# A change to a kernel

A Trainium2 kernel in Tile for eight cores. Each change is traced through the code before it is run; then its result is given, and at the end why.

## The reference

~~~python
import numpy as np
import jax
import jax.numpy as jnp
def _softmax(x, axis=-1):
    return jax.nn.softmax(x, axis=axis)
def _gelu(x):
    return jax.nn.gelu(x, approximate=True)
def _silu(x):
    return jax.nn.silu(x)
def _sigmoid(x):
    return jax.nn.sigmoid(x)
def _layernorm(x, axis=-1, eps=1e-05):
    m = jnp.mean(x, axis=axis, keepdims=True)
    v = jnp.var(x, axis=axis, keepdims=True)
    return (x - m) / jnp.sqrt(v + eps)
def _scatter_add(tgt, idx, src, axis=0):
    return tgt.at[idx].add(src)
def _segment_sum(src, seg, n):
    return jax.ops.segment_sum(src, seg, n)
kernel_name = 'mk_adj_ffn_d1_adj_r2_e09bed'
def setup_float32(seed: int=0):
    np.random.seed(seed)
    _w = jnp.asarray
    def _rec_inputs():
        import jax
        import jax.numpy as jnp
        _gk = jax.random.key(0)
        x = -0.0002928 + 1 * jax.random.normal(jax.random.fold_in(_gk, 1), (128, 128, 256), jnp.float32)
        _a = jax.random.bernoulli(jax.random.fold_in(_gk, 2), 0.0625, (128, 128))
        _a = jnp.logical_or(_a, jnp.swapaxes(_a, -1, -2))
        _a = jnp.logical_or(_a, jnp.eye(128, dtype=bool))
        _af = _a.astype(jnp.float32)
        adj = _af
        return (x, adj)
    x, adj = _rec_inputs()
    def _L0_gnn_setup():
        import jax, jax.numpy as jnp
        import numpy as np
        B, N, D, H = (4, 1024, 256, 8)
        HD = D // H
        key = jax.random.key(0)
        ks = jax.random.split(key, 10)
        x = jax.random.normal(ks[0], (B, N, D), dtype=jnp.float32)
        adj = (jax.random.uniform(ks[1], (N, N)) < 0.1).astype(jnp.float32)
        s = 1.0 / np.sqrt(D)
        Wq = jax.random.normal(ks[2], (D, D), dtype=jnp.float32) * s
        Wk = jax.random.normal(ks[3], (D, D), dtype=jnp.float32) * s
        Wv = jax.random.normal(ks[4], (D, D), dtype=jnp.float32) * s
        Wo = jax.random.normal(ks[5], (D, D), dtype=jnp.float32) * s
        bq = jnp.zeros((D,), jnp.float32)
        bk = jnp.zeros((D,), jnp.float32)
        bv = jnp.zeros((D,), jnp.float32)
        bo = jnp.zeros((D,), jnp.float32)
        return {'x': x, 'adj': adj, 'Wq': Wq, 'bq': bq, 'Wk': Wk, 'bk': bk, 'Wv': Wv, 'bv': bv, 'Wo': Wo, 'bo': bo}
    _L0_gnn_all = _L0_gnn_setup()
    _L0_gnn_in = {k: v for k, v in _L0_gnn_all.items() if k in ('Wq', 'bq', 'Wk', 'bk', 'Wv', 'bv', 'Wo', 'bo')}
    del _L0_gnn_all
    def _L0_ffn_setup():
        import jax, jax.numpy as jnp
        import numpy as np
        NUM_EXPERTS = 8
        TOP_K = 2
        key = jax.random.key(0)
        ks = jax.random.split(key, 5)
        B, N, E, H, X = (8, 1024, 256, 384, NUM_EXPERTS)
        s_in = 0.02
        return {'x': jax.random.normal(ks[0], (B, N, E), dtype=jnp.float32), 'Wg': jax.random.normal(ks[1], (E, X), dtype=jnp.float32) * s_in, 'bg': jnp.zeros((X,), dtype=jnp.float32), 'W1': jax.random.normal(ks[2], (X, E, H), dtype=jnp.float32) * (1.0 / np.sqrt(E)), 'b1': jnp.zeros((X, H), dtype=jnp.float32), 'W2': jax.random.normal(ks[3], (X, H, E), dtype=jnp.float32) * (1.0 / np.sqrt(H)), 'b2': jnp.zeros((X, E), dtype=jnp.float32)}
    _L0_ffn_all = _L0_ffn_setup()
    _L0_ffn_in = {k: v for k, v in _L0_ffn_all.items() if k in ('Wg', 'bg', 'W1', 'b1', 'W2', 'b2')}
    del _L0_ffn_all
    return {'x': x, 'adj': adj, 'L0_gnn_Wq': _L0_gnn_in['Wq'], 'L0_gnn_bq': _L0_gnn_in['bq'], 'L0_gnn_Wk': _L0_gnn_in['Wk'], 'L0_gnn_bk': _L0_gnn_in['bk'], 'L0_gnn_Wv': _L0_gnn_in['Wv'], 'L0_gnn_bv': _L0_gnn_in['bv'], 'L0_gnn_Wo': _L0_gnn_in['Wo'], 'L0_gnn_bo': _L0_gnn_in['bo'], 'L0_ffn_Wg': _L0_ffn_in['Wg'], 'L0_ffn_bg': _L0_ffn_in['bg'], 'L0_ffn_W1': _L0_ffn_in['W1'], 'L0_ffn_b1': _L0_ffn_in['b1'], 'L0_ffn_W2': _L0_ffn_in['W2'], 'L0_ffn_b2': _L0_ffn_in['b2']}
def reference_float32(x, adj, L0_gnn_Wq, L0_gnn_bq, L0_gnn_Wk, L0_gnn_bk, L0_gnn_Wv, L0_gnn_bv, L0_gnn_Wo, L0_gnn_bo, L0_ffn_Wg, L0_ffn_bg, L0_ffn_W1, L0_ffn_b1, L0_ffn_W2, L0_ffn_b2):
    import jax
    import jax.numpy as jnp
    def _L0_gnn_ref(x, adj, Wq, bq, Wk, bk, Wv, bv, Wo, bo):
        import jax, jax.numpy as jnp
        import numpy as np
        B, N, D, H = (4, 1024, 256, 8)
        HD = D // H
        b, n, d = x.shape
        q = (x @ Wq + bq).reshape(b, n, H, HD)
        k = (x @ Wk + bk).reshape(b, n, H, HD)
        v = (x @ Wv + bv).reshape(b, n, H, HD)
        scores = jnp.einsum('bqhd,bkhd->bhqk', q, k) / jnp.sqrt(jnp.float32(HD))
        scores = scores + (1.0 - adj)[None, None, :, :] * -1000000000.0
        attn = jax.nn.softmax(scores, axis=-1)
        out = jnp.einsum('bhqk,bkhd->bqhd', attn, v).reshape(b, n, d)
        return out @ Wo + bo
    def _L0_ffn_ref(x, Wg, bg, W1, b1, W2, b2):
        import jax, jax.numpy as jnp
        import numpy as np
        NUM_EXPERTS = 8
        TOP_K = 2
        scores = jnp.einsum('bne,ex->bnx', x, Wg) + bg
        topk_vals, topk_idx = jax.lax.top_k(scores, TOP_K)
        gates = jax.nn.softmax(topk_vals, axis=-1)
        h = jnp.einsum('bne,xeh->bnxh', x, W1) + b1
        h = jax.nn.gelu(h, approximate=False)
        expert_out = jnp.einsum('bnxh,xhe->bnxe', h, W2) + b2
        onehot = jax.nn.one_hot(topk_idx, NUM_EXPERTS, dtype=x.dtype)
        combine = jnp.einsum('bnk,bnkx->bnx', gates, onehot)
        out = jnp.einsum('bnx,bnxe->bne', combine, expert_out)
        return out
    x = x + _L0_gnn_ref(_layernorm(x, axis=-1), adj, L0_gnn_Wq, L0_gnn_bq, L0_gnn_Wk, L0_gnn_bk, L0_gnn_Wv, L0_gnn_bv, L0_gnn_Wo, L0_gnn_bo)
    x = x + _L0_ffn_ref(_layernorm(x, axis=-1), L0_ffn_Wg, L0_ffn_bg, L0_ffn_W1, L0_ffn_b1, L0_ffn_W2, L0_ffn_b2)
    return x
_drawn_inputs = setup_float32
def setup_float32(seed=0):
    import zlib
    import numpy as np
    out = dict(_drawn_inputs(seed))
    spreads = {'L0_gnn_bq': (0.0, 0.1),
     'L0_gnn_bk': (0.0, 0.1),
     'L0_gnn_bv': (0.0, 0.1),
     'L0_gnn_bo': (0.0, 0.1),
     'L0_ffn_bg': (0.0, 0.1),
     'L0_ffn_b1': (0.0, 0.1),
     'L0_ffn_b2': (0.0, 0.1)}
    factors = {}
    for name, (base, spread) in spreads.items():
        noise = np.random.default_rng([zlib.crc32(name.encode()), seed]).standard_normal(out[name].shape)
        drawn = base * np.exp(spread * noise) if base else spread * noise
        out[name] = jnp.asarray(drawn.astype(out[name].dtype))
    for name, factor in factors.items():
        out[name] = (out[name] * factor).astype(out[name].dtype)
    return out
def setup_inputs():
    return {k: jnp.asarray(v).astype(jnp.bfloat16) for k, v in setup_float32(0).items()}
def reference(**inputs):
    out = reference_float32(**{k: v.astype(jnp.float32) for k, v in inputs.items()})
    return jax.tree.map(lambda v: v.astype(jnp.bfloat16), out)
~~~

## The kernel

This version passes the check below. Lines that stand in the diff are not repeated here, as marked.

~~~python
# ... lines 1 to 14 stand in the diff
    import contextlib
    nc = tc.nc
# ... lines 17 to 72 stand in the diff
        bo_f = cst.tile([128, D], HF, name="bo_f")
        nc.gpsimd.memset(bo_f[:], 0.0)
# ... lines 75 to 93 stand in the diff
            for j in range(n):
                nc.vector.bn_stats(out=stt[:, j, :], in_=src(j))
                nc.vector.bn_aggr(out=mv[:, j, :], in_=stt[:, j, :])
            rs = wk.tile([128, n], F32, name="rs" + nm)
            ve = wk.tile([128, n], F32, name="ve" + nm)
# ... lines 99 to 226 stand in the diff
                cc.remote_dma_broadcast_einops(dst[:], ob[:], remote_sem=recv, repeat="R p j f -> S p R j f")
                cc.wait_inc(recv, 16, acquire=[dst[:]])
# ... lines 229 to 231 stand in the diff
~~~

## The check

Each version is built for the chip and then run in the instruction-level simulator with its race detector on. The run must end, and the outputs must be finite and agree with the reference within bounds. A version can fail by a data race, a semaphore race, a deadlock, NaN or inf, wrong values, a read of memory that it has not written, or a refusal by the build. The simulator fills memory that was never written with NaN and refuses most reads of bytes that still belong to an earlier tile. Tile gives a tile its slot at its first write; tiles of one tag take their slots in the order in which the code first writes them, while other ready work may be reordered; a deadlock over slots is found when the kernel is built. The race detector takes semaphore waits and drains, with what follows from them, as order. Queue order serves between TensorE's matmuls and transposes, except in the row-tile case below; on another engine it does not order a compute instruction's write after an earlier compute instruction's read, whatever the distance. It also counts as data races, when nothing orders them, two engines on one PSUM bank and 32-partition quadrant, reads included; two matmuls from different row tiles of one tiling mode into one bank and quadrant; and two Pool instructions in which different Q7 cores both read or both write the same 16 partitions, the cores being counted from each operand's start partition. A wait on an engine's compute instruction covers its earlier compute instructions. Most reads of SBUF or PSUM bytes last written under another tensor's name are refused, padding included.

## Change 1, to the kernel above

~~~diff
--- before.py
+++ after.py
@@ -1,14 +1,23 @@
 import numpy as np
+import concourse.bass as bass
 from concourse import mybir
 BF = mybir.dt.bfloat16
 HF = mybir.dt.float16
 F32 = mybir.dt.float32
+I32 = mybir.dt.int32
+U32 = mybir.dt.uint32
 ALU = mybir.AluOpType
 AF = mybir.ActivationFunctionType
 AX = mybir.AxisListType
 NB, D, NE, HID = 16, 256, 8, 384
 SCALE = float(1.0 / np.sqrt(32.0))
-DEN_SCALE = 2.0 ** -40
+DEN_SCALE = 2.0 ** -14
+NSEG = 2
+TPS = NB // NSEG
+CAP = TPS * 128
+BS = 256
+NBLK = (2 * CAP - NE) // BS + NE
+ROWS = NE * CAP + BS
 def input_shard_spec():
     return {"x": (("core_a", "core_b", "hbm"), None, None)}
 def kernel(tc, ins, outs):
@@ -17,56 +26,62 @@
     out = outs[0]
     g = lambda n: ins["L0_" + n]
     with contextlib.ExitStack() as st:
+        st.enter_context(nc.allow_low_precision(reason="integer-valued indices and counts"))
         cst = st.enter_context(tc.sbuf_pool(name="cst", bufs=1))
         wk = st.enter_context(tc.sbuf_pool(name="wk", bufs=2))
+        fk = st.enter_context(tc.sbuf_pool(name="fk", bufs=3))
         pt = st.enter_context(tc.psum_pool(name="pt", bufs=1))
-        pm = st.enter_context(tc.psum_pool(name="pm", bufs=3))
-        psc = st.enter_context(tc.psum_pool(name="psc", bufs=1))
+        pm = st.enter_context(tc.psum_pool(name="pm", bufs=7))
         x_sb = cst.tile([128, NB, D], BF, name="x_sb")
         wq = cst.tile([128, 2, D], BF, name="wq")
         wkk = cst.tile([128, 2, D], BF, name="wkk")
         wv = cst.tile([128, 2, D], BF, name="wv")
         wo = cst.tile([128, 2, D], BF, name="wo")
         wg = cst.tile([128, 2, NE], BF, name="wg")
-        w1 = cst.tile([128, NE, 2, HID], BF, name="w1")
-        w2 = cst.tile([128, NE, 3, D], BF, name="w2")
+        w1 = cst.tile([128, NE * 2 * HID], BF, name="w1")
+        w2 = cst.tile([128, NE * 3 * D], BF, name="w2")
         adj = cst.tile([128, 128], BF, name="adj")
-        brow = cst.tile([48, 128], BF, name="brow")
+        brow = cst.tile([8, 128], BF, name="brow")
+        b1r = cst.tile([NE, HID], BF, name="b1r")
+        b2r = cst.tile([NE, D], BF, name="b2r")
         bo_row = cst.tile([1, D], BF, name="bo_row")
         bg_row = cst.tile([128, NE], BF, name="bg_row")
         xr = ins["x"].rearrange("b t d -> t b d")
-        nc.sync.dma_start(out=x_sb[:, 0:4, :], in_=xr[:, 0:4, :])
+        nc.sync.dma_start(out=x_sb[:, 0:2, :], in_=xr[:, 0:2, :])
         nc.scalar.dma_start(out=wq[:], in_=g("gnn_Wq").rearrange("(c p) n -> p c n", p=128))
+        nc.sync.dma_start(out=x_sb[:, 2:4, :], in_=xr[:, 2:4, :])
         nc.scalar.dma_start(out=wkk[:], in_=g("gnn_Wk").rearrange("(c p) n -> p c n", p=128))
-        nc.scalar.dma_start(out=adj[:], in_=ins["adj"][:, :])
-        nc.sync.dma_start(out=wv[:], in_=g("gnn_Wv").rearrange("(c p) n -> p c n", p=128))
         nc.sync.dma_start(out=brow[0:2, :], in_=g("gnn_bq").rearrange("(c p) -> c p", p=128))
         nc.sync.dma_start(out=brow[2:4, :], in_=g("gnn_bk").rearrange("(c p) -> c p", p=128))
         nc.sync.dma_start(out=brow[4:6, :], in_=g("gnn_bv").rearrange("(c p) -> c p", p=128))
-        nc.sync.dma_start(out=brow[6:30, :], in_=g("ffn_b1").rearrange("e (c p) -> (e c) p", p=128))
-        nc.sync.dma_start(out=brow[30:46, :], in_=g("ffn_b2").rearrange("e (c p) -> (e c) p", p=128))
+        nc.scalar.dma_start(out=adj[:], in_=ins["adj"][:, :])
+        nc.scalar.dma_start(out=wv[:], in_=g("gnn_Wv").rearrange("(c p) n -> p c n", p=128))
         nc.scalar.dma_start(out=wo[:], in_=g("gnn_Wo").rearrange("(c p) n -> p c n", p=128))
         nc.sync.dma_start(out=bo_row[:], in_=g("gnn_bo").rearrange("(o n) -> o n", o=1))
         nc.sync.dma_start(out=wg[:], in_=g("ffn_Wg").rearrange("(c p) n -> p c n", p=128))
         nc.gpsimd.dma_start(out=bg_row[:], in_=g("ffn_bg").rearrange("(o n) -> o n", o=1).to_broadcast([128, NE]))
-        for k in range(1, 4):
+        nc.sync.dma_start(out=x_sb[:, 4:8, :], in_=xr[:, 4:8, :])
+        nc.sync.dma_start(out=b2r[:], in_=g("ffn_b2")[:, :])
+        nc.sync.dma_start(out=b1r[:], in_=g("ffn_b1")[:, :])
+        for k in range(2, 4):
             nc.sync.dma_start(out=x_sb[:, 4 * k:4 * k + 4, :], in_=xr[:, 4 * k:4 * k + 4, :])
-        for k in range(2):
-            nc.scalar.dma_start(out=w1[:, 4 * k:4 * k + 4], in_=g("ffn_W1")[4 * k:4 * k + 4].rearrange("e (c p) n -> p e c n", p=128))
-            nc.sync.dma_start(out=w2[:, 4 * k:4 * k + 4], in_=g("ffn_W2")[4 * k:4 * k + 4].rearrange("e (c p) n -> p e c n", p=128))
+        zt = cst.tile([128, 22 * D], HF, name="zt")
+        nc.vector.memset(zt[:].bitcast(F32), 0.0)
+        xg = [nc.dram_tensor(f"xg{s}", (ROWS, D), HF) for s in range(NSEG)]
+        yg = [nc.dram_tensor(f"yg{s}", (NBLK * BS, D), HF) for s in range(NSEG)]
+        zin = zt[:].unsqueeze(1).to_broadcast([128, 3, 22 * D])
+        nc.sync.dma_start(out=xg[0][:, :].rearrange("(p a r) d -> p a (r d)", p=128, a=3), in_=zin)
+        nc.sync.dma_start(out=w1[:].rearrange("p (e c n) -> p e c n", e=NE, c=2), in_=g("ffn_W1").rearrange("e (c p) n -> p e c n", p=128))
+        nc.sync.dma_start(out=w2[:].rearrange("p (e c n) -> p e c n", e=NE, c=3), in_=g("ffn_W2").rearrange("e (c p) n -> p e c n", p=128))
+        nc.sync.dma_start(out=xg[1][:, :].rearrange("(p a r) d -> p a (r d)", p=128, a=3), in_=zin)
         idh = cst.tile([128, 128], HF, name="idh")
         idb = cst.tile([128, 128], BF, name="idb")
         nc.gpsimd.memset(idb[:], 1.0)
         nc.gpsimd.affine_select(out=idb[:], in_=idb[:], pattern=[[-1, 128]], compare_op=ALU.is_equal,
                                 fill=0.0, base=0, channel_multiplier=1)
         nc.vector.tensor_copy(idh[:], idb[:])
-        b2z = cst.tile([128, NE, D], BF, name="b2z")
-        nc.gpsimd.memset(b2z[:], 0.0)
-        nc.scalar.dma_start(out=b2z[0:1], in_=g("ffn_b2").rearrange("(o e) n -> o e n", o=1))
         mhalf = cst.tile([128, 4], F32, name="mhalf")
         nc.gpsimd.memset(mhalf[:], -0.5)
-        ones_c = cst.tile([128, 32], BF, name="ones_c")
-        nc.gpsimd.memset(ones_c[:], DEN_SCALE)
         row1 = cst.tile([128, 128], HF, name="row1")
         nc.gpsimd.memset(row1[:], 0.0)
         nc.gpsimd.memset(row1[0:1, :], 1.0)
@@ -75,19 +90,46 @@
         mb = cst.tile([128, 128], BF, name="mb")
         big = 1e9 / SCALE
         nc.vector.tensor_scalar(out=mb[:], in0=adj[:], scalar1=big, scalar2=-big, op0=ALU.mult, op1=ALU.add)
-        bT = cst.tile([128, 48], F32, name="bT")
+        ones_h = cst.tile([128, 128], HF, name="ones_h")
+        nc.gpsimd.memset(ones_h[:], 1.0)
+        tri = cst.tile([128, 128], HF, name="tri")
+        nc.gpsimd.affine_select(out=tri[:], in_=ones_h[:], pattern=[[1, 128]], compare_op=ALU.is_gt,
+                                fill=0.0, base=0, channel_multiplier=-1)
+        iota_e = cst.tile([128, NE], F32, name="iota_e")
+        iota_i = cst.tile([128, 64], I32, name="iota_i")
+        nc.gpsimd.iota(iota_i[:, 0:NE], pattern=[[1, NE]], base=0, channel_multiplier=0)
+        nc.vector.tensor_copy(iota_e[:], iota_i[:, 0:NE])
+        iota_b = cst.tile([128, NBLK], F32, name="iota_b")
+        nc.gpsimd.iota(iota_i[:, 8:8 + NBLK], pattern=[[1, NBLK]], base=0, channel_multiplier=0)
+        nc.vector.tensor_copy(iota_b[:], iota_i[:, 8:8 + NBLK])
+        iota_p = cst.tile([128, 1], F32, name="iota_p")
+        nc.gpsimd.iota(iota_i[:, 40:41], pattern=[[1, 1]], base=0, channel_multiplier=1)
+        nc.vector.tensor_copy(iota_p[:], iota_i[:, 40:41])
+        ebase = cst.tile([128, NE], F32, name="ebase")
+        nc.vector.tensor_scalar(out=ebase[:], in0=iota_e[:], scalar1=float(CAP), scalar2=None, op0=ALU.mult)
+        b256 = cst.tile([128, NBLK], F32, name="b256")
+        nc.vector.tensor_scalar(out=b256[:], in0=iota_b[:], scalar1=float(BS), scalar2=None, op0=ALU.mult)
+        i256 = cst.tile([128, CAP // BS], F32, name="i256")
+        nc.vector.tensor_scalar(out=i256[:], in0=iota_b[:, 0:CAP // BS], scalar1=float(BS), scalar2=None, op0=ALU.mult)
+        le8 = cst.tile([128, NE, NE], F32, name="le8")
+        nc.vector.tensor_tensor(out=le8[:], in0=iota_e[:].unsqueeze(1).to_broadcast([128, NE, NE]),
+                                in1=iota_e[:].unsqueeze(2).to_broadcast([128, NE, NE]), op=ALU.is_le)
+        bT = cst.tile([128, 8], F32, name="bT")
         tb = pt.tile([128, 512], BF, name="tb", tag="tp")
-        nc.tensor.transpose(tb[:, 0:46], brow[0:46, :], idb[0:46, 0:46])
-        nc.vector.tensor_copy(bT[:, 0:46], tb[:, 0:46])
+        nc.tensor.transpose(tb[:, 0:6], brow[0:6, :], idb[0:6, 0:6])
+        nc.vector.tensor_copy(bT[:, 0:6], tb[:, 0:6])
         bvT = cst.tile([128, 2], BF, name="bvT")
         nc.vector.tensor_copy(bvT[:], tb[:, 4:6])
         pb = pm.tile([128, 512], F32, name="pb", tag="mm")
         for c in range(2):
             nc.tensor.matmul(pb[0:1, 0:D], bvT[:, c:c + 1], wo[:, c, :], start=(c == 0), stop=(c == 1))
         nc.vector.tensor_tensor(out=bo_f[0:1, :], in0=pb[0:1, 0:D], in1=bo_row[:], op=ALU.add)
-        xn2T = cst.tile([128, 2, NB * 128], HF, name="xn2T")
         x1 = cst.tile([128, NB, D], F32, name="x1")
-        G = cst.tile([128, NB, NE], F32, name="G")
+        oh = cst.tile([128, NB, 2, NE], HF, name="oh")
+        pos = cst.tile([128, NB, 2], F32, name="pos")
+        posi = cst.tile([128, NB, 2], I32, name="posi")
+        gidx = cst.tile([128, NB, 2], I32, name="gidx")
+        gt = cst.tile([128, NB, 2], F32, name="gt")
         def layernorm_stats(src, n, nm):
             stt = wk.tile([128, n, 6], F32, name="stt" + nm)
             mv = wk.tile([128, n, 2], F32, name="mv" + nm)
@@ -99,128 +141,240 @@
             nc.vector.tensor_scalar(out=ve[:], in0=mv[:, :, 1], scalar1=1e-5, scalar2=None, op0=ALU.add)
             nc.gpsimd.tensor_tensor(out=rs[:], in0=ve[:], in1=mhalf[:, 0:n], op=ALU.pow)
             return mv, rs
-        for q in range(4):
-            mv, rs = layernorm_stats(lambda j: x_sb[:, 4 * q + j, :], 4, "a")
-            xn = wk.tile([128, 4, D], HF, name="xn")
+        acc_prev = [None]
+        def unit(u):
+            t = 2 * u
+            seg = t // TPS
+            mv, rs = layernorm_stats(lambda j: x_sb[:, t + j, :], 2, "a")
+            xn = wk.tile([128, 2, D], HF, name="xn")
+            for j in range(2):
+                nc.vector.tensor_scalar(out=xn[:, j, :], in0=x_sb[:, t + j, :], scalar1=mv[:, j, 0:1],
+                                        scalar2=rs[:, j:j + 1], op0=ALU.subtract, op1=ALU.mult)
+            tp = pt.tile([128, 2, 2, 128], HF, name="tp", tag="tp")
+            for c in range(2):
+                for j in range(2):
+                    nc.tensor.transpose(tp[:, c, j, :], xn[:, j, 128 * c:128 * c + 128], idh[:])
+            xnT = wk.tile([128, 2, 256], HF, name="xnT")
+            nc.vector.tensor_copy(xnT[:], tp[:].rearrange("p c j n -> p c (j n)"))
+            qk = []
+            for w, b0 in ((wq, 0), (wkk, 2)):
+                dst = wk.tile([128, 2, 256], HF, name=f"qk{b0}")
+                ps = pm.tile([128, 2, 256], F32, name="ps", tag="mm")
+                for c in range(2):
+                    for k in range(2):
+                        nc.tensor.matmul(ps[:, c, :], w[:, k, 128 * c:128 * c + 128], xnT[:, k, :], start=(k == 0), stop=(k == 1))
+                for c in range(2):
+                    nc.scalar.activation(dst[:, c, :], ps[:, c, :], AF.Identity, bias=bT[:, b0 + c:b0 + c + 1])
+                qk.append(dst)
+            qT, kT = qk
+            v = wk.tile([128, 2, 8, 33], HF, name="v")
+            nc.gpsimd.memset(v[:, :, :, 32:33], DEN_SCALE)
+            ps = pm.tile([128, 2, D], F32, name="psv", tag="mm")
+            for j in range(2):
+                for k in range(2):
+                    nc.tensor.matmul(ps[:, j, :], xnT[:, k, 128 * j:128 * j + 128], wv[:, k, :],
+                                     start=(k == 0), stop=(k == 1))
+            nc.scalar.copy(v[:, :, :, 0:32], ps[:].rearrange("p j (h d) -> p j h d", h=8))
+            E_ = wk.tile([128, 4, 2, 2, 128], BF, name="E_")
+            scs = []
+            for r in range(4):
+                sc = pm.tile([128, 2, 2, 128], F32, name="sc", tag="mm")
+                scs.append(sc)
+                nc.tensor.matmul(sc[:], mb[:], idb[:].unsqueeze(1).to_broadcast([128, 4, 128]),
+                                 start=True, stop=False, skip_group_check=True)
+            for b in range(2):
+                for c in range(2):
+                    for r in range(4):
+                        nc.tensor.matmul(scs[r][:, b, c, :], kT[32 * r:32 * r + 32, c, 128 * b:128 * b + 128],
+                                         qT[32 * r:32 * r + 32, c, 128 * b:128 * b + 128], start=False,
+                                         stop=(b == 1 and c == 1), skip_group_check=True)
+            for r in range(4):
+                nc.scalar.activation(E_[:, r], scs[r][:], AF.Exp, scale=SCALE)
+            an = wk.tile([128, 2, 8, 32], HF, name="an")
+            for b in range(2):
+                nm = pm.tile([128, 8, 33], F32, name="nm", tag="mm")
+                for c in range(2):
+                    for r in range(4):
+                        h = 4 * c + r
+                        nc.tensor.matmul(nm[:, h, :], E_[:, r, b, c, :], v[:, b, h, :], start=True, stop=True)
+                rec = wk.tile([128, 8], F32, name="rec")
+                nc.vector.reciprocal(rec[:], nm[:, :, 32])
+                nc.vector.scalar_tensor_tensor(out=an[:, b], in0=nm[:, :, 0:32], scalar=DEN_SCALE,
+                                               in1=rec[:].unsqueeze(2).to_broadcast([128, 8, 32]), op0=ALU.mult, op1=ALU.mult)
+            tp = pt.tile([128, 2, 2, 128], HF, name="tpa", tag="tp")
+            for j in range(2):
+                for c in range(2):
+                    nc.tensor.transpose(tp[:, j, c, :], an[:, j, 4 * c:4 * c + 4, :].rearrange("p h d -> p (h d)"), idh[:])
+            aT = wk.tile([128, 2, 2, 128], HF, name="aT")
+            nc.vector.tensor_copy(aT[:], tp[:])
+            xp = pm.tile([128, 2, D], F32, name="xp", tag="mm")
+            for j in range(2):
+                nc.tensor.matmul(xp[:, j, :], idb[:], x_sb[:, t + j, :], start=True, stop=False)
+                nc.tensor.matmul(xp[:, j, :], row1[:], bo_f[:], start=False, stop=False)
+                for c in range(2):
+                    nc.tensor.matmul(xp[:, j, :], aT[:, j, c, :], wo[:, c, :], start=False, stop=(c == 1))
+            nc.scalar.copy(x1[:, t:t + 2, :], xp[:])
+            mv2, rs2 = layernorm_stats(lambda j: xp[:, j, :], 2, "b")
+            xn2 = wk.tile([128, 2, D], HF, name="xn2", bufs=4)
+            for j in range(2):
+                nc.vector.tensor_scalar(out=xn2[:, j, :], in0=x1[:, t + j, :], scalar1=mv2[:, j, 0:1],
+                                        scalar2=rs2[:, j:j + 1], op0=ALU.subtract, op1=ALU.mult)
+            tp = pt.tile([128, 2, 2, 128], HF, name="tp2", tag="tp")
+            for c in range(2):
+                for j in range(2):
+                    nc.tensor.transpose(tp[:, c, j, :], xn2[:, j, 128 * c:128 * c + 128], idh[:])
+            xn2T = wk.tile([128, 2, 256], HF, name="xn2T")
+            nc.vector.tensor_copy(xn2T[:], tp[:].rearrange("p c j n -> p c (j n)"))
+            rp = pm.tile([128, 2, NE], F32, name="rp", tag="mm")
+            for j in range(2):
+                for c in range(2):
+                    nc.tensor.matmul(rp[:, j, :], xn2T[:, c, 128 * j:128 * j + 128], wg[:, c, :],
+                                     start=(c == 0), stop=(c == 1))
+            s = wk.tile([128, 2, NE], F32, name="s")
+            nc.vector.tensor_tensor(out=s[:], in0=rp[:], in1=bg_row[:].unsqueeze(1).to_broadcast([128, 2, NE]), op=ALU.add)
+            mx = wk.tile([128, 2, 8], F32, name="mx")
+            ix = wk.tile([128, 2, 8], U32, name="ix")
+            for j in range(2):
+                nc.vector.max(out=mx[:, j, :], in_=s[:, j, :])
+                nc.vector.max_index(out=ix[:, j, :], in_max=mx[:, j, :], in_values=s[:, j, :])
+            ixf = wk.tile([128, 2, 2], F32, name="ixf")
+            nc.vector.tensor_copy(ixf[:], ix[:, :, 0:2])
+            nc.vector.tensor_tensor(out=oh[:, t:t + 2], in0=iota_e[:].unsqueeze(1).unsqueeze(1).to_broadcast([128, 2, 2, NE]),
+                                    in1=ixf[:].unsqueeze(3).to_broadcast([128, 2, 2, NE]), op=ALU.is_equal)
+            A = wk.tile([128, 2, NE], HF, name="A")
+            nc.vector.tensor_tensor(out=A[:], in0=oh[:, t:t + 2, 0, :], in1=oh[:, t:t + 2, 1, :], op=ALU.add)
+            rk = pm.tile([128, 2, NE], F32, name="rk", tag="mm")
+            first = t % TPS == 0
+            for j in range(2):
+                nc.tensor.matmul(rk[:, j, :], tri[:], A[:, j, :], start=True, stop=(first and j == 0))
+                if not first:
+                    nc.tensor.matmul(rk[:, j, :], ones_h[:], acc_prev[0][:], start=False, stop=(j == 0))
+                if j == 1:
+                    nc.tensor.matmul(rk[:, j, :], ones_h[:], A[:, 0, :], start=False, stop=True)
+            acc = wk.tile([128, NE], HF, name="acc", bufs=3)
+            nc.vector.tensor_tensor(out=acc[:], in0=A[:, 0, :], in1=A[:, 1, :], op=ALU.add)
+            if not first:
+                nc.vector.tensor_tensor(out=acc[:], in0=acc[:], in1=acc_prev[0][:], op=ALU.add)
+            acc_prev[0] = acc
+            rkb = wk.tile([128, 2, NE], F32, name="rkb")
+            nc.vector.tensor_tensor(out=rkb[:], in0=rk[:], in1=ebase[:].unsqueeze(1).to_broadcast([128, 2, NE]), op=ALU.add)
+            tmp = wk.tile([128, 2, 2, NE], F32, name="tmp")
+            nc.vector.tensor_tensor(out=tmp[:], in0=oh[:, t:t + 2], in1=rkb[:].unsqueeze(2).to_broadcast([128, 2, 2, NE]), op=ALU.mult)
+            nc.vector.tensor_reduce(out=pos[:, t:t + 2, :], in_=tmp[:], axis=AX.X, op=ALU.add)
+            nc.vector.tensor_copy(posi[:, t:t + 2, :], pos[:, t:t + 2, :])
+            for j in range(2):
+                for k in range(2):
+                    inst = nc.gpsimd.indirect_dma_start(
+                        out=xg[seg][:, :], out_offset=bass.IndirectOffsetOnAxis(ap=posi[:, t + j, k:k + 1], axis=0),
+                        in_=xn2[:, j, :], in_offset=None)
+                    tc.declare_no_dep(inst.ins, group=f"sc{seg}", reason="scatters write distinct rows")
+                    tc.add_to_no_dep_group(f"sc{seg}", inst.ins)
+            d12 = wk.tile([128, 2], F32, name="d12")
+            nc.vector.tensor_tensor(out=d12[:], in0=mx[:, :, 1], in1=mx[:, :, 0], op=ALU.subtract)
+            ge = wk.tile([128, 2], F32, name="ge")
+            nc.scalar.activation(ge[:], d12[:], AF.Exp)
+            gp = wk.tile([128, 2], F32, name="gp")
+            nc.vector.tensor_scalar(out=gp[:], in0=ge[:], scalar1=1.0, scalar2=None, op0=ALU.add)
+            nc.vector.reciprocal(gt[:, t:t + 2, 0], gp[:])
+            nc.vector.tensor_tensor(out=gt[:, t:t + 2, 1], in0=gt[:, t:t + 2, 0], in1=ge[:], op=ALU.mult)
+            gg = wk.tile([128, 2, 2, NE], F32, name="gg")
+            nc.vector.tensor_tensor(out=gg[:], in0=oh[:, t:t + 2], in1=gt[:, t:t + 2, :].unsqueeze(3).to_broadcast([128, 2, 2, NE]), op=ALU.mult)
+            G = wk.tile([128, 2, NE], HF, name="G")
+            nc.vector.tensor_tensor(out=G[:], in0=gg[:, :, 0, :], in1=gg[:, :, 1, :], op=ALU.add)
+            tg = pt.tile([128, 2, 128], HF, name="tg", tag="tp")
+            for j in range(2):
+                nc.tensor.transpose(tg[0:NE, j, :], G[:, j, :], idh[:])
+            GT = wk.tile([NE, 2, 128], HF, name="GT")
+            nc.vector.tensor_copy(GT[:], tg[0:NE])
+            bp = pm.tile([128, 2, D], F32, name="bp", tag="mm")
+            for j in range(2):
+                nc.tensor.matmul(bp[:, j, :], GT[:, j, :], b2r[:], start=True, stop=True)
+            nc.vector.tensor_tensor(out=x1[:, t:t + 2, :], in0=x1[:, t:t + 2, :], in1=bp[:], op=ALU.add)
+        def table(seg):
+            cp = pm.tile([128, NE], F32, name="cp", tag="mm")
+            nc.tensor.matmul(cp[:], ones_h[:], acc_prev[0][:], start=True, stop=True)
+            n256 = CAP // BS
+            gtm = wk.tile([128, NE, n256], F32, name="gtm")
+            nc.vector.tensor_tensor(out=gtm[:], in0=cp[:].unsqueeze(2).to_broadcast([128, NE, n256]),
+                                    in1=i256[:].unsqueeze(1).to_broadcast([128, NE, n256]), op=ALU.is_gt)
+            nbk = wk.tile([128, NE], F32, name="nbk")
+            nc.vector.tensor_reduce(out=nbk[:], in_=gtm[:], axis=AX.X, op=ALU.add)
+            lm = wk.tile([128, NE, NE], F32, name="lm")
+            nc.vector.tensor_tensor(out=lm[:], in0=le8[:], in1=nbk[:].unsqueeze(1).to_broadcast([128, NE, NE]), op=ALU.mult)
+            ends = wk.tile([128, NE], F32, name="ends")
+            nc.vector.tensor_reduce(out=ends[:], in_=lm[:], axis=AX.X, op=ALU.add)
+            geb = wk.tile([128, NBLK, NE], F32, name="geb")
+            nc.vector.tensor_tensor(out=geb[:], in0=iota_b[:].unsqueeze(2).to_broadcast([128, NBLK, NE]),
+                                    in1=ends[:].unsqueeze(1).to_broadcast([128, NBLK, NE]), op=ALU.is_ge)
+            ebk = wk.tile([128, NBLK], F32, name="ebk")
+            nc.vector.tensor_reduce(out=ebk[:], in_=geb[:], axis=AX.X, op=ALU.add)
+            voff = wk.tile([128, NE], F32, name="voff")
+            nc.vector.tensor_scalar(out=voff[:], in0=nbk[:], scalar1=-float(BS), scalar2=float(CAP), op0=ALU.mult, op1=ALU.add)
+            nc.vector.tensor_tensor(out=geb[:], in0=geb[:], in1=voff[:].unsqueeze(1).to_broadcast([128, NBLK, NE]), op=ALU.mult)
+            off = wk.tile([128, NBLK], F32, name="off")
+            nc.vector.tensor_reduce(out=off[:], in_=geb[:], axis=AX.X, op=ALU.add)
+            nc.vector.tensor_tensor(out=off[:], in0=off[:], in1=b256[:], op=ALU.add)
+            tbl = wk.tile([1, 2, NBLK], I32, name="tbl")
+            nc.vector.tensor_scalar(out=tbl[:, 0, :], in0=off[0:1, :], scalar1=float(NE * CAP), scalar2=None, op0=ALU.min)
+            nc.vector.tensor_scalar(out=tbl[:, 1, :], in0=ebk[0:1, :], scalar1=float(NE - 1), scalar2=768.0, op0=ALU.min, op1=ALU.mult)
+            ohb = wk.tile([NE, NBLK], BF, name="ohb")
+            nc.vector.tensor_scalar(out=ohb[:], in0=ebk[0:NE, :], scalar1=iota_p[0:NE, :], scalar2=None, op0=ALU.is_equal)
+            bps = pm.tile([128, 3, NBLK], F32, name="bps", tag="mm")
+            for c in range(3):
+                nc.tensor.matmul(bps[:, c, :], b1r[:, 128 * c:128 * c + 128], ohb[:], start=True, stop=True)
+            bias = wk.tile([128, 3, NBLK], F32, name="bias")
+            nc.vector.tensor_copy(bias[:], bps[:])
+            dl = wk.tile([128, NE], F32, name="dl")
+            nc.vector.tensor_tensor(out=dl[:], in0=ends[:], in1=nbk[:], op=ALU.subtract)
+            nc.vector.scalar_tensor_tensor(out=dl[:], in0=dl[:], scalar=float(BS), in1=ebase[:], op0=ALU.mult, op1=ALU.subtract)
+            a, b = seg * TPS, (seg + 1) * TPS
+            dm = wk.tile([128, TPS, 2, NE], F32, name="dm")
+            nc.vector.tensor_tensor(out=dm[:], in0=oh[:, a:b], in1=dl[:].unsqueeze(1).unsqueeze(1).to_broadcast([128, TPS, 2, NE]), op=ALU.mult)
+            dr = wk.tile([128, TPS, 2], F32, name="dr")
+            nc.vector.tensor_reduce(out=dr[:], in_=dm[:], axis=AX.X, op=ALU.add)
+            nc.vector.tensor_tensor(out=gidx[:, a:b, :], in0=dr[:], in1=pos[:, a:b, :], op=ALU.add)
+            _, offs = nc.values_load_multi_w_load_instructions(tbl[0:1, 0, :], engines=[mybir.EngineType.SP], min_val=0, max_val=NE * CAP)
+            _, wofs = nc.values_load_multi_w_load_instructions(tbl[0:1, 1, :], engines=[mybir.EngineType.PE], min_val=0, max_val=(NE - 1) * 768)
+            return offs, wofs, bias
+        def block(seg, b, offs, wofs, bias):
+            xb = fk.tile([128, 2, D], HF, name="xb")
+            nc.sync.dma_start(out=xb[:], in_=xg[seg][bass.ds(offs[b], BS), :].rearrange("(j p) d -> p j d", p=128))
+            tp = pt.tile([128, 2, 2, 128], HF, name="tpb", tag="tp")
+            for c in range(2):
+                for j in range(2):
+                    nc.tensor.transpose(tp[:, c, j, :], xb[:, j, 128 * c:128 * c + 128], idh[:])
+            xT = fk.tile([128, 2, 256], HF, name="xT")
+            nc.vector.tensor_copy(xT[:], tp[:].rearrange("p c j n -> p c (j n)"))
+            hT = fk.tile([128, 3, 256], HF, name="hT")
+            for c in range(3):
+                ps = pm.tile([128, 256], F32, name="ps1", tag="mm")
+                for k in range(2):
+                    nc.tensor.matmul(ps[:], w1[:, bass.ds(wofs[b] + (k * HID + 128 * c), 128)], xT[:, k, :],
+                                     start=(k == 0), stop=(k == 1))
+                nc.scalar.activation(hT[:, c, :], ps[:], AF.Gelu, bias=bias[:, c, b:b + 1])
+            yp = pm.tile([128, 2, D], F32, name="yp", tag="mm")
+            for j in range(2):
+                for c in range(3):
+                    nc.tensor.matmul(yp[:, j, :], hT[:, c, 128 * j:128 * j + 128], w2[:, bass.ds(wofs[b] + c * D, D)],
+                                     start=(c == 0), stop=(c == 2))
+            yb = fk.tile([128, 2, D], HF, name="yb")
+            nc.vector.tensor_copy(yb[:], yp[:])
+            nc.sync.dma_start(out=yg[seg][BS * b:BS * b + BS, :].rearrange("(j p) d -> p j d", p=128), in_=yb[:])
+        def combine(q):
+            seg = 4 * q // TPS
+            ob = fk.tile([128, 4, D], BF, name="ob", bufs=4)
             for j in range(4):
-                nc.vector.tensor_scalar(out=xn[:, j, :], in0=x_sb[:, 4 * q + j, :], scalar1=mv[:, j, 0:1],
-                                        scalar2=rs[:, j:j + 1], op0=ALU.subtract, op1=ALU.mult)
-            xnT = wk.tile([128, 2, 512], HF, name="xnT")
-            for c in range(2):
-                tp = pt.tile([128, 512], HF, name="tp", tag="tp")
-                for j in range(4):
-                    nc.tensor.transpose(tp[:, 128 * j:128 * j + 128], xn[:, j, 128 * c:128 * c + 128], idh[:])
-                nc.vector.tensor_copy(xnT[:, c, :], tp[:])
-            qT = wk.tile([128, 2, 512], HF, name="qT")
-            kT = wk.tile([128, 2, 512], HF, name="kT")
-            for w, dst, b0 in ((wq, qT, 0), (wkk, kT, 2)):
-                for c in range(2):
-                    ps = pm.tile([128, 512], F32, name="ps", tag="mm")
-                    for k in range(2):
-                        nc.tensor.matmul(ps[:], w[:, k, 128 * c:128 * c + 128], xnT[:, k, :], start=(k == 0), stop=(k == 1))
-                    nc.scalar.activation(dst[:, c, :], ps[:], AF.Identity, bias=bT[:, b0 + c:b0 + c + 1])
-            v = wk.tile([128, 4, D], HF, name="v")
-            for jj in range(2):
-                ps = pm.tile([128, 2, D], F32, name="psv", tag="mm")
-                for j in range(2):
-                    for k in range(2):
-                        nc.tensor.matmul(ps[:, j, :], xnT[:, k, 128 * (2 * jj + j):128 * (2 * jj + j) + 128], wv[:, k, :],
-                                         start=(k == 0), stop=(k == 1))
-                nc.vector.tensor_copy(v[:, 2 * jj:2 * jj + 2, :], ps[:])
-            for u in range(2):
-                sc = psc.tile([128, 4, 2, 2, 128], F32, name="sc")
-                for r in range(4):
-                    nc.tensor.matmul(sc[:, r, :, :, :], mb[:], idb[:].unsqueeze(1).to_broadcast([128, 4, 128]),
-                                     start=True, stop=False, skip_group_check=True)
-                for b in range(2):
-                    t0 = 128 * (2 * u + b)
-                    for c in range(2):
-                        for r in range(4):
-                            nc.tensor.matmul(sc[:, r, b, c, :], kT[32 * r:32 * r + 32, c, t0:t0 + 128],
-                                             qT[32 * r:32 * r + 32, c, t0:t0 + 128], start=False,
-                                             stop=(b == 1 and c == 1), skip_group_check=True)
-                E_ = wk.tile([128, 4, 2, 2, 128], BF, name="E_")
-                for r in range(4):
-                    nc.scalar.activation(E_[:, r], sc[:, r], AF.Exp, scale=SCALE)
-                den = pm.tile([128, 2, 2, 128], F32, name="den", tag="mm")
-                num = pm.tile([128, 2, 2, 128], F32, name="num", tag="mm")
-                for r in range(4):
-                    nc.tensor.matmul(den[32 * r:32 * r + 32, :, :, :], ones_c[:], E_[:, r], start=True, stop=True)
-                for b in range(2):
-                    for c in range(2):
-                        for r in range(4):
-                            h = c * 4 + r
-                            nc.tensor.matmul(num[32 * r:32 * r + 32, b, c, :], v[:, 2 * u + b, 32 * h:32 * h + 32],
-                                             E_[:, r, b, c, :], start=True, stop=True)
-                rec = wk.tile([128, 2, 2, 128], F32, name="rec")
-                nc.vector.reciprocal(rec[:], den[:])
-                aT = wk.tile([128, 2, 2, 128], HF, name="aT")
-                nc.vector.scalar_tensor_tensor(out=aT[:], in0=num[:], scalar=DEN_SCALE, in1=rec[:], op0=ALU.mult, op1=ALU.mult)
-                xp = pm.tile([128, 2, D], F32, name="xp", tag="mm")
-                for b in range(2):
-                    t = 4 * q + 2 * u + b
-                    nc.tensor.matmul(xp[:, b, :], idb[:], x_sb[:, t, :], start=True, stop=False)
-                    nc.tensor.matmul(xp[:, b, :], row1[:], bo_f[:], start=False, stop=False)
-                    for c in range(2):
-                        nc.tensor.matmul(xp[:, b, :], aT[:, b, c, :], wo[:, c, :], start=False, stop=(c == 1))
-                t = 4 * q + 2 * u
-                nc.scalar.copy(x1[:, t:t + 2, :], xp[:])
-                mv2, rs2 = layernorm_stats(lambda j: xp[:, j, :], 2, "b")
-                xn2 = wk.tile([128, 2, D], HF, name="xn2")
-                for j in range(2):
-                    nc.vector.tensor_scalar(out=xn2[:, j, :], in0=x1[:, t + j, :], scalar1=mv2[:, j, 0:1],
-                                            scalar2=rs2[:, j:j + 1], op0=ALU.subtract, op1=ALU.mult)
-                tp = pt.tile([128, 2, 2, 128], HF, name="tp2", tag="tp")
-                for c in range(2):
-                    for j in range(2):
-                        nc.tensor.transpose(tp[:, c, j, :], xn2[:, j, 128 * c:128 * c + 128], idh[:])
-                nc.vector.tensor_copy(xn2T[:, :, 128 * t:128 * t + 256], tp[:].rearrange("p c j n -> p c (j n)"))
-                rp = pm.tile([128, 2, NE], F32, name="rp", tag="mm")
-                for j in range(2):
-                    for c in range(2):
-                        nc.tensor.matmul(rp[:, j, :], xn2T[:, c, 128 * (t + j):128 * (t + j) + 128], wg[:, c, :],
-                                         start=(c == 0), stop=(c == 1))
-                s = wk.tile([128, 2, NE], F32, name="s")
-                nc.vector.tensor_tensor(out=s[:], in0=rp[:], in1=bg_row[:].unsqueeze(1).to_broadcast([128, 2, NE]), op=ALU.add)
-                mx = wk.tile([128, 2, 8], F32, name="mx")
-                e12 = wk.tile([128, 2, NE], F32, name="e12")
-                rsum = wk.tile([128, 2], F32, name="rsum")
-                for j in range(2):
-                    nc.vector.max(out=mx[:, j, :], in_=s[:, j, :])
-                d12 = wk.tile([128, 2], F32, name="d12")
-                nc.vector.tensor_tensor(out=d12[:], in0=mx[:, :, 1], in1=mx[:, :, 0], op=ALU.subtract)
-                ge = wk.tile([128, 2], F32, name="ge")
-                nc.scalar.activation(ge[:], d12[:], AF.Exp)
-                nc.vector.tensor_scalar(out=rsum[:], in0=ge[:], scalar1=1.0, scalar2=None, op0=ALU.add)
-                nc.vector.reciprocal(rsum[:], rsum[:])
-                nc.vector.tensor_tensor(out=e12[:], in0=s[:], in1=mx[:, :, 0:1].to_broadcast([128, 2, NE]), op=ALU.is_equal)
-                nc.vector.tensor_tensor(out=s[:], in0=s[:], in1=mx[:, :, 1:2].to_broadcast([128, 2, NE]), op=ALU.is_equal)
-                nc.vector.tensor_tensor(out=s[:], in0=s[:], in1=ge[:].unsqueeze(2).to_broadcast([128, 2, NE]), op=ALU.mult)
-                nc.vector.tensor_tensor(out=s[:], in0=s[:], in1=e12[:], op=ALU.add)
-                nc.vector.tensor_tensor(out=G[:, t:t + 2, :], in0=s[:], in1=rsum[:].unsqueeze(2).to_broadcast([128, 2, NE]), op=ALU.mult)
-        for q in range(4):
-            acc = x1[:, 4 * q:4 * q + 4, :]
-            for e in range(NE):
-                hT = wk.tile([128, 3, 512], HF, name="hT")
-                for c in range(3):
-                    ps = pm.tile([128, 512], F32, name="ps1", tag="mm")
-                    for k in range(2):
-                        nc.tensor.matmul(ps[:], w1[:, e, k, 128 * c:128 * c + 128], xn2T[:, k, 512 * q:512 * q + 512],
-                                         start=(k == 0), stop=(k == 1))
-                    nc.scalar.activation(hT[:, c, :], ps[:], AF.Gelu, bias=bT[:, 6 + 3 * e + c:7 + 3 * e + c])
-                for jj in range(2):
-                    yp = pm.tile([128, 2, D], F32, name="yp", tag="mm")
-                    for j in range(2):
-                        t0 = 128 * (2 * jj + j)
-                        nc.tensor.matmul(yp[:, j, :], row1[:], b2z[:, e, :], start=True, stop=False)
-                        for c in range(3):
-                            nc.tensor.matmul(yp[:, j, :], hT[:, c, t0:t0 + 128], w2[:, e, c, :], start=False, stop=(c == 2))
-                    for j in range(2):
-                        t = 4 * q + 2 * jj + j
-                        nc.vector.scalar_tensor_tensor(out=x1[:, t, :], in0=yp[:, j, :], scalar=G[:, t, e:e + 1],
-                                                       in1=x1[:, t, :], op0=ALU.mult, op1=ALU.add)
-            ob = wk.tile([128, 4, D], BF, name="ob")
-            nc.gpsimd.tensor_copy(ob[:], acc)
+                t = 4 * q + j
+                ys = []
+                for k in range(2):
+                    y = fk.tile([128, D], HF, name=f"y{k}")
+                    nc.gpsimd.indirect_dma_start(out=y[:], out_offset=None, in_=yg[seg][:, :],
+                                                 in_offset=bass.IndirectOffsetOnAxis(ap=gidx[:, t, k:k + 1], axis=0))
+                    ys.append(y)
+                nc.vector.scalar_tensor_tensor(out=x1[:, t, :], in0=ys[0][:], scalar=gt[:, t, 0:1], in1=x1[:, t, :],
+                                               op0=ALU.mult, op1=ALU.add)
+                nc.vector.scalar_tensor_tensor(out=ob[:, j, :], in0=ys[1][:], scalar=gt[:, t, 1:2], in1=x1[:, t, :],
+                                               op0=ALU.mult, op1=ALU.add)
             dst = cst.tile([128, 8, 4, D], BF, name=f"ev{q}")
             with tc.collective(replica_groups=[list(range(8))], shared_outs=[dst[:]], sems=1) as cc:
                 (recv,) = cc.sems
@@ -229,3 +383,17 @@
             for r in range(8):
                 eng = nc.sync if r % 2 == 0 else nc.scalar
                 eng.dma_start(out=out[16 * r + 4 * q:16 * r + 4 * q + 4].rearrange("b t d -> t b d"), in_=dst[:, r])
+        for u in range(4):
+            unit(u)
+        tb0 = table(0)
+        for u in range(4, 8):
+            unit(u)
+        for b in range(NBLK):
+            block(0, b, *tb0)
+        tb1 = table(1)
+        for q in range(2):
+            combine(q)
+        for b in range(NBLK):
+            block(1, b, *tb1)
+        for q in range(2, 4):
+            combine(q)
~~~

### Trace

1. The diff, hunk by hunk.
 - Constants: DEN_SCALE goes from 2^-40 to 2^-14; NSEG=2, TPS=8, CAP=1024, BS=256, NBLK=(2048-8)//256+8=7+8=15, ROWS=8192+256=8448.
 - Pools: `fk` (3) is new, `pm` goes from 3 to 7 buffers, `psc` goes.
 - Loads: flat `w1` and `w2`, `b1r`, `b2r`, smaller `brow`; zero fill of DRAM `xg0`, `xg1`; DRAM `yg0`, `yg1`.
 - Constants: `tri`, iotas, `ebase`, `le8`, `i256`; persistent `oh`, `pos`, `posi`, `gidx`, `gt`.
 - Body: `unit`, `table`, `block`, `combine`; the schedule is at the end.

2. Space. `pt` has 1 buffer and `pm` 7, each tile at most 2048 bytes: `sc` is 2*2*128*4=2048, `nm` 8*33*4=1056, `psv`, `xp`, `yp` and `bp` 2048. Eight banks, exactly PSUM. In SBUF the largest are four `ev` tiles of 16384, `x1` of 16384, `w1` and `w2` of 12288 each and `zt` of 11264. With smaller tiles this stays below about 208 KiB.

3. Can seven `mm` slots deadlock? The most held together is four `scs`. Their masks are written r=0..3, then scores, then four Exps read them. `nm` needs `E_`, which needs only scores and those Exps. No holder waits on a later `mm` tile. With the single `tp` slot, each user is transposed and then copied by Vector before the next first write. `acc` has 3 slots and each unit needs its own and the previous one. No cycle appears.

4. Row tiles. For r=3, `kT[96:128, c, ...]` and `qT[96:128, ...]` go to `scs[3]`, so each 32-row tile owns one bank; the mask matmul has K=128, another tiling mode. Could a later K=8 matmul (`bp`, `bps`) take a bank used by row tile 3? It does so only after Exp has read `sc`, and the slot release carries that order. Closed.

5. Attention. `scs[r]` starts with the mask, start=True, and the scores accumulate with start=False over the same bank. The output is [key, query]. `nm[:, h, :]` = E_.T @ v gives [query, 33], with column 32 holding the sum times 2^-14. That constant is the smallest normal fp16, so it is exact. `an` is num*2^-14/(2^-14*sum). `v[..., 32:33]` comes from Pool and `v[..., 0:32]` from Scalar, so all 33 columns are written. Transposing heads 4c..4c+3 gives a 128-row chunk matching `wo[:, c, :]`. Values hold.

6. Several groups share one bank in `nm`, `rk`, `rp`, `yp`. The Trainium skill's PSUM page says a start clears the whole bank's bits, not data. In `rk`, j=0 ends (tri, then acc_prev) before j=1 starts, and likewise in `yp`. No open group is cut.

7. Rank. `tri` keeps 1 where n-p>0, so `rk` counts earlier partitions strictly. First trip t=0: j=0 has tri only, stop=True; j=1 adds `A[:, 0]`. Trip t=2 adds `acc_prev`. At t=8, `first` is true and counting restarts. Last trip t=14 uses the acc of t=12. Counts reach 8 per partition, exact in fp16. `pos`=1024e+rank, at most 8191; one expert gets at most 1024 tokens, so rows are distinct and in range.

8. `vector.max` and `max_index` have 8 values each. The 4-D broadcasts have three free dims. `ixf` is read from `ix[:, :, 0:2]`, written by both j. Operands of two-input Vector operations start at partition 0. Legal.

9. Does the zero fill cover xg? 128*3*22=8448 rows, 22*256 elements per run: exact. `zt` is written through a bitcast of the same tensor. A tail row that no token fills reads zero, not NaN.

10. Scatters are exempted from order: `declare_no_dep(..., group=f"sc{seg}")`, and only scatters join the group. The zero fill and the block load are not members, so fill→scatter and scatter→load dependencies remain as far as the printed lines show. Rows of two scatters are disjoint by step 7. Whether the load retains all 16 exempted writers, rather than the last, is behaviour of the builder not printed. This is the thinnest place, but no line shows an order lost. `xn2` has four slots and its release covers the scatter's read.

11. Table by hand. Suppose counts are 300, 200, ...: `nbk`=2, 1, ... from thresholds 0, 256, 512, 768. `le8[a,b]` is b<=a, so `ends`=2, 3, .... Block 0: no end passed, off 0. Block 2: end 2 passed, off=(1024-512)+512=1024, the base of expert 1. For blocks past the last end, off is 8192 or more, clipped to 8192; 8192+256=8448=ROWS. The weight index is at most 7*768=5376; `w1` end 5376+384+256+128=6144, `w2` end 5376+512+256=6144: both exact.

12. Can 15 blocks be too few? The sum of ceil(c/256) over eight experts with total 2048 is at most 15. Enough.

13. Bias. `ohb` on partitions 0..7 compares `ebk` with `iota_p`; an unused block has ebk=8, giving a zero bias. `bps[:, c, b]` is b1 by hidden chunk, matching `bias[:, c, b:b+1]`.

14. `geb` is overwritten by the voff product only after `ebk` has reduced it; `off` then reduces the product. Same-engine dependencies are generated by the framework. Registers: 15 per table on SP and on PE; at most 30 live if both overlap. No printed limit contradicts this.

15. Block. The row order `(j p)` at load matches hT columns 128*j and the store. Every `yg` row 256b..256b+255, b=0..14, is written. `gidx`=256*start_e+rank, below 3840. The gather follows all 15 stores as a read of the whole `yg[seg]`.

16. Combine. `x1` holds the residual plus the gate-weighted b2 from `bp`; GT is [8, 128] per j and b2r [8, 256]. Each y is scaled by `gt`: 1/(1+e) and e/(1+e). `seg=4*q//8` gives 0, 0, 1, 1. The `ob` tag has four slots for four broadcasts, so none is reused while remote DMAs read it. `gidx[:, a:b]` for segment 1 is written by `table(1)` before `combine(2)`.

17. xg and yg orders cross queues: SWDGE scatter, SP load, SP store, SWDGE gather. The DMA page of the Trainium skill demands the completion semaphore, not queue order; those waits must come from dependency tracking, and no line switches it off except among scatters.

18. Weighing. Index arithmetic, space, bank use and initialisation all close. The riskiest new access is the xg block load after exempted scatters; `add_to_no_dep_group(f"sc{seg}", inst.ins)` limits the exemption to writers of distinct rows. If anything fails, a race there is the likeliest. The forecast is a pass.

Verdict before the run: it passes the check (chance of passing: 70 in 100).

### Result

The version passed the check.

## Why change 1 passed

A near version produced NaN or inf:

~~~text
concourse.bass_interp.WorkerFailure: Worker process crashed during simulation: 1 (exit code 1), 2 (exit code 1), 3 (exit code 1), 4 (exit code 1), 5 (exit code 1), 6 (exit code 1), 7 (exit code 1), 8 (exit code 1)
Worker 1 raised bass_rust.NonfiniteError: xg0 has 58624 nan elements, 89.453125%
(The other workers' errors are in this exception's `raised`, and on stderr.)
~~~

From that version to this one:

~~~diff
--- before.py
+++ after.py
@@ -66,6 +66,13 @@
         for k in range(2, 4):
             nc.sync.dma_start(out=x_sb[:, 4 * k:4 * k + 4, :], in_=xr[:, 4 * k:4 * k + 4, :])
+        zt = cst.tile([128, 22 * D], HF, name="zt")
+        nc.vector.memset(zt[:].bitcast(F32), 0.0)
+        xg = [nc.dram_tensor(f"xg{s}", (ROWS, D), HF) for s in range(NSEG)]
+        yg = [nc.dram_tensor(f"yg{s}", (NBLK * BS, D), HF) for s in range(NSEG)]
+        zin = zt[:].unsqueeze(1).to_broadcast([128, 3, 22 * D])
+        nc.sync.dma_start(out=xg[0][:, :].rearrange("(p a r) d -> p a (r d)", p=128, a=3), in_=zin)
         nc.sync.dma_start(out=w1[:].rearrange("p (e c n) -> p e c n", e=NE, c=2), in_=g("ffn_W1").rearrange("e (c p) n -> p e c n", p=128))
         nc.sync.dma_start(out=w2[:].rearrange("p (e c n) -> p e c n", e=NE, c=3), in_=g("ffn_W2").rearrange("e (c p) n -> p e c n", p=128))
+        nc.sync.dma_start(out=xg[1][:, :].rearrange("(p a r) d -> p a (r d)", p=128, a=3), in_=zin)
         idh = cst.tile([128, 128], HF, name="idh")
         idb = cst.tile([128, 128], BF, name="idb")
@@ -124,6 +131,4 @@
         gidx = cst.tile([128, NB, 2], I32, name="gidx")
         gt = cst.tile([128, NB, 2], F32, name="gt")
-        xg = [nc.dram_tensor(f"xg{s}", (ROWS, D), HF) for s in range(NSEG)]
-        yg = [nc.dram_tensor(f"yg{s}", (NBLK * BS, D), HF) for s in range(NSEG)]
         def layernorm_stats(src, n, nm):
             stt = wk.tile([128, n, 6], F32, name="stt" + nm)
~~~

The weak place is the block load. `block` always fetches 256 rows, `xg[seg][bass.ds(offs[b], BS), :]`, but the scatters write one row per token-and-choice, so an expert's last block, unless it is full, has a tail that no scatter reaches. Unused blocks, with `off` clipped to `NE * CAP` = 8192, read the 256 spare rows that no scatter ever writes.

The near version declared `xg` without filling it. Its message fits one such load: 58624 / 0.89453125 = 65536 elements = 256 rows of 256, and 58624 / 256 = 229 rows never written, leaving 27 filled. The message names `xg0`, which is likely a partly filled last block of an expert; it does not name the instruction.

The lines that differ add `zt`, its memset and the two DMAs `in_=zin`, and move the `xg` and `yg` declarations up to them. Each DMA covers 128 × 3 × 22 = 8448 rows, exactly `ROWS`, and is written before any scatter in the code. Only scatters join the no-dep group, so fill before scatter and scatter before load keep their order. Zero rows give finite `yg` rows that no `gidx` addresses.

The deciding rule, that the simulator fills memory that was never written with NaN, comes from the check; the message confirms it for `xg0`.

On a chip. No chip run of this version is shown, and a pass in the simulator leaves that open.

The trace in hindsight. Step 9 decided it: 128 × 3 × 22 = 8448 = `ROWS`, with 22 × 256 elements per run, so "a tail row that no token fills reads zero, not NaN". Step 11 supplies the other half: 8192 + 256 = 8448 for the clipped blocks. Step 10's doubt whether the load waits for all 16 exempted scatters per segment (4 units × 2 × 2), and step 17's cross-queue waits, rested on builder behaviour not printed; the pass shows that no race was reported there in the simulator, not which scatters the load waits for. Step 14's register count also rested on an unseen limit, and the build accepted it. Step 18 ranked the scatter exemption riskiest, whereas the near version broke on the fill of step 9.

To carry over. When a kernel scatters rows to a DRAM buffer and reads them back in fixed-size blocks, count the rows each block reads against the rows scattered, including the tails and unused blocks, and find the fill that covers the difference.
